# A change to a kernel

A Trainium2 kernel in raw Bass. Each change is traced through the code before it is run; then its result is given, and at the end why.

## The inputs

From the reference program:

~~~python
kernel_name = 'mk_dlrm_tower_d1_rec_r8_039e06'
~~~

The reference program's inputs, by name, type and shape:

~~~text
dense_ctx: float32 [512, 16]
ids: int32 [512, 32]
tbl_0: float32 [125000, 64]
tbl_1: float32 [1000, 64]
tbl_2: float32 [1250, 64]
tbl_3: float32 [125000, 64]
tbl_4: float32 [12500, 64]
tbl_5: float32 [1000, 64]
tbl_6: float32 [1000, 64]
tbl_7: float32 [1250, 64]
tbl_8: float32 [12500, 64]
tbl_9: float32 [1250, 64]
tbl_10: float32 [1250, 64]
tbl_11: float32 [125000, 64]
tbl_12: float32 [1250, 64]
tbl_13: float32 [1250, 64]
tbl_14: float32 [1000, 64]
tbl_15: float32 [1250, 64]
tbl_16: float32 [12500, 64]
tbl_17: float32 [1000, 64]
tbl_18: float32 [1000, 64]
tbl_19: float32 [1250, 64]
tbl_20: float32 [1000, 64]
tbl_21: float32 [12500, 64]
tbl_22: float32 [1250, 64]
tbl_23: float32 [12500, 64]
tbl_24: float32 [12500, 64]
tbl_25: float32 [1250, 64]
tbl_26: float32 [1250, 64]
tbl_27: float32 [1000, 64]
tbl_28: float32 [12500, 64]
tbl_29: float32 [1250, 64]
tbl_30: float32 [1250, 64]
tbl_31: float32 [1000, 64]
W_top1: float32 [272, 512]
b_top1: float32 [512]
W_top2: float32 [512, 256]
b_top2: float32 [256]
W_top3: float32 [256, 1]
L0_rec_W0: float32 [128, 1024]
L0_rec_b0: float32 [128]
L0_rec_W1: float32 [128, 4096]
L0_rec_b1: float32 [128]
~~~

## The kernel

This version passes the check below.

~~~python
from contextlib import ExitStack
import numpy as np
import concourse.bass as bass
from concourse import mybir
B, F, DE, H = 512, 32, 64, 128
P = 128
NC = B // P
HF = F // 2
NS = HF // 2
NX = HF * HF
NBK = 2 * NS
BW = HF + 4
NP = NBK * BW
NQ = 4
CW = NP // NQ
TB = HF + 1
NT = NBK // NQ * TB
NN = NT + 1
BP = P // 2
KB = 4
NK = BP // KB
NJ = NK // 2
KP = 2 * KB
XW = HF + NS
PPS = 2
F1, F2 = 512, 256
DC = 16
NG = 8
NDT = (NN + 3) // 4
VORDER = [*[("cross", m) for m in range(HF, F)], *[("near", m) for m in range(HF)],
          *[("cross", m) for m in range(HF)], *[("near", m) for m in range(HF, F)]]
DSTART = (0, 2, 4, 7, 9, 11, 13, 16, NDT)
WARM = 10
XPAIR = {j: j - 1 for j in range(1, NG)}
TILES = {1: (10, 9, 9, 9, 9, 9), 2: (10, 10, 10, 9, 9, 9), 3: (10, 10, 10, 9, 9, 9)}
AHEAD, BEHIND = (10, 8, 8), 12
GFIELDS = (5, 4, 4, 4, 4, 4, 4, 3)
LAYER = {6: "h1", 7: "h2"}
def gather_group(f):
    return max(f - 1, 0) // 4
def coefficient_groups(j):
    return range(DSTART[j], DSTART[j + 1])
def bank_uses():
    uses = [(("x", 0, g), 4 + g % 2) for g in range(NG)]
    for j in range(NJ):
        uses += [(("d", 0, n), 5 + n % 2) for n in coefficient_groups(j)]
        if j in XPAIR:
            uses.append((("x", 1, XPAIR[j]), 4))
    later = [("x", 1, NG - 1)]
    for c in range(1, NC):
        for j in range(NJ):
            if j in LAYER:
                later.append((LAYER[j], c - 1, 0))
            if c < NC - 1 and j in XPAIR:
                later.append(("x", c + 1, XPAIR[j]))
        later.append(("y", c - 1, 0))
        if c < NC - 1:
            later.append(("x", c + 1, NG - 1))
    return uses + [(use, 4 + i % 2) for i, use in enumerate(later)]
def build(nc, ids, tables, near_a, near_b, cross_a, cross_b, w1t, w0z, b0, b1, ctxt, wt1, bt1, wt2, bt2, wt3, out):
    f32, i32 = mybir.dt.float32, mybir.dt.int32
    ALU, ACT = mybir.AluOpType, mybir.ActivationFunctionType
    with ExitStack() as ctx:
        def sb(name, shape, dt=f32):
            return ctx.enter_context(nc.sbuf_tensor(name, shape, dt))
        def sem(name):
            return ctx.enter_context(nc.semaphore(name))
        xt_n, u_n = BP * 2 * XW, CW * P
        U_AT = 2 * xt_n
        D_AT = U_AT + u_n
        MAIN_N = U_AT + 2 * u_n
        main = sb("main", [P, MAIN_N])
        XT = main[:, 0:U_AT].rearrange("p (c b m) -> p c b m", c=2, m=2 * XW)
        U = main[:, U_AT:MAIN_N].rearrange("p (c n h b) -> p c n h b", c=2, h=2, b=BP)
        W1T = main[:, U_AT:U_AT + F * H].rearrange("p (m o) -> p m o", m=F)
        near_at = U_AT + F * H
        NEAR, NEAR_B = [main[:, near_at + i * NQ * NN:near_at + (i + 1) * NQ * NN].rearrange("p (q n) -> p q n", q=NQ)
                        for i in range(2)]
        cross_at = near_at + 2 * NQ * NN
        CROSS, CROSS_B = [main[:, cross_at + i * NX:cross_at + (i + 1) * NX] for i in range(2)]
        assert cross_at + 2 * NX <= D_AT and NN <= CW
        D = main[:, D_AT:D_AT + NN * P].rearrange("p (n q m) -> p n q m", q=NQ, m=F)
        coef = sb("coef", [P, NN * H])
        DT = coef[:, :].rearrange("p (n o) -> p n o", o=H)
        FX = coef[:, 0:F * NX].rearrange("p (m n) -> p m n", m=F)
        def in_main(at, dims):
            return bass.AP(main[:, 0:1].tensor, at, [[MAIN_N, P]] + dims)
        def in_fx(at, dims):
            return bass.AP(coef[:, 0:1].tensor, at, [[NN * H, P]] + dims)
        PP = sb("PP", [P, PPS, KP, NP])
        W0Z = sb("W0Z", [P, 8, H])
        ZT = sb("ZT", [P, 2, P])
        XG = sb("XG", [P, F + 1, DE])
        WT1, WT1C, WT2 = sb("WT1", [P, 2, F1]), sb("WT1C", [P, F1]), sb("WT2", [P, 4, F2])
        H1, H2, Y = sb("H1", [P, 4, P]), sb("H2", [P, 2, P]), sb("Y", [1, B])
        CTX = sb("CTX", [P, B])
        ident = sb("ident", [P, P])
        idx = sb("idx", [P, NC, F], i32)
        b0s, b1s = sb("b0s", [P, 1]), sb("b1s", [P, 1])
        b64 = sb("b64", [P, 2])
        bt1s, bt2s, wt3s = sb("bt1s", [P, 4]), sb("bt2s", [P, 2]), sb("wt3s", [P, 2])
        psum = ctx.enter_context(nc.psum_tensor("psum", [P, 8, 512], f32))
        bank = [psum[:, i, :] for i in range(8)]
        XP = bank[7][:, 0:KP * F].rearrange("p (b m) -> p b m", m=F)
        def in_xp(at, dims):
            return bass.AP(psum[:, 0, 0:1].tensor, 7 * 512 + at, [[8 * 512, P]] + dims)
        ids_in, cross_in, near_in, small_in = sem("ids_in"), sem("cross_in"), sem("near_in"), sem("small_in")
        w1_in = [sem(f"w1_in{i}") for i in range(8)]
        w0z_in, mlp_in = sem("w0z_in"), sem("mlp_in")
        id_zero, id_done = sem("id_zero"), sem("id_done")
        gathered = [sem(f"gathered{i}") for i in range(NG)]
        zeroed, padded = sem("zeroed"), sem("padded")
        cross_sum, near_sum, b_sum = sem("cross_sum"), sem("near_sum"), sem("b_sum")
        v_mm, v_ev = sem("v_mm"), sem("v_ev")
        moved = sem("moved")
        dt_mm = sem("dt_mm")
        pair_act, pair_dve = sem("pair_act"), sem("pair_dve")
        x_mm = sem("x_mm")
        xt_full, wrapped = sem("xt_full"), sem("wrapped")
        pp_ready, e_ready, xp_ready = sem("pp_ready"), sem("e_ready"), sem("xp_ready")
        t_mm, u_ev = sem("t_mm"), sem("u_ev")
        z_mm, z_ev = sem("z_mm"), sem("z_ev")
        h1_mm, h1_ev, h2_mm, h2_ev = sem("h1_mm"), sem("h1_ev"), sem("h2_mm"), sem("h2_ev")
        y_mm, y_ev, out_done = sem("y_mm"), sem("y_ev"), sem("out_done")
        pair_uses = bank_uses()
        pair_bank, pair_out, pair_before, last_use, counts = {}, {}, {}, {}, {pair_act: 0, pair_dve: 0}
        for use, to in pair_uses:
            by = pair_dve if use[0] == "d" and use[2] % 2 else pair_act
            counts[by] += 1
            pair_bank[use] = to
            pair_out[use] = by, counts[by]
            if to in last_use:
                pair_before[use] = last_use[to]
            last_use[to] = use
        def coefficient_slot(n):
            return coef[:, 4 * n * H:min(4 * n + 4, NN) * H]
        block = ctx.enter_context(nc.Block())
        @block.sync
        def _(sp):
            sp.dma_start(idx[:, :, :], ids).then_inc(ids_in, 16)
            sp.dma_start(CROSS, cross_a).then_inc(cross_in, 16)
            sp.dma_start(CROSS_B, cross_b).then_inc(cross_in, 16)
            for i in (4, 5, 6, 7, 0, 1, 2, 3):
                sp.dma_start(W1T[:, 4 * i:4 * i + 4, :], w1t[:, 4 * i:4 * i + 4, :]).then_inc(w1_in[i], 16)
            sp.dma_start(W0Z[:, :, :], w0z).then_inc(w0z_in, 16)
            sp.dma_start(WT1[:, :, :], wt1[0:2 * P, :].rearrange("(k p) n -> p k n", p=P)).then_inc(mlp_in, 16)
            sp.wait_ge(padded, 2)
            sp.dma_start(WT1C[0:DC, :], wt1[2 * P:, :]).then_inc(mlp_in, 16)
            sp.dma_start(WT2[:, :, :], wt2.rearrange("(k p) n -> p k n", p=P)).then_inc(mlp_in, 16)
            sp.wait_ge(y_ev, 1)
            sp.dma_start(out.rearrange("b o -> o b"), Y[:, :]).then_inc(out_done, 16)
            sp.wait_ge(out_done, 16)
        @block.gpsimd
        def _(pool):
            pool.memset(ident[:, :], 0.0).then_inc(id_zero, 1)
            pool.wait_ge(id_zero, 1)
            pool.affine_select(out=ident[:, :], in_=ident[:, :], compare_op=ALU.not_equal, fill=1.0, base=0,
                               pattern=[[-1, P]], channel_multiplier=1).then_inc(id_done, 1)
            pool.wait_ge(ids_in, 16)
            for c in range(NC):
                if c:
                    pool.wait_ge(wrapped, c)
                for f in range(F):
                    g = gather_group(f)
                    if c and f == sum(GFIELDS[:g]):
                        pool.wait_ge(gathered[g], 16 * GFIELDS[g] * c)
                    if c and f % 4 == 0:
                        pool.wait_ge(x_mm, NG * (c - 1) + f // 4 + 1)
                    pool.indirect_dma_start(
                        out=XG[:, f, :], out_offset=None, in_=tables[f],
                        in_offset=bass.IndirectOffsetOnAxis(ap=idx[:, c, f:f + 1], axis=0),
                    ).then_inc(gathered[g], 16)
        @block.vector
        def _(dve):
            v = nc.vector
            v.memset(CTX[:, :], 0.0).then_inc(padded, 1)
            v.memset(WT1C[:, :], 0.0).then_inc(padded, 1)
            dve.wait_ge(cross_in, 32)
            v.tensor_tensor(CROSS, CROSS, CROSS_B, ALU.add).then_inc(cross_sum, 1)
            ends = PP[:, :, :, :].rearrange("p s b (n w) -> p (s b) n w", w=BW)
            v.memset(ends[:, :, 0:1, BW - 1], 1.0).then_inc(zeroed, 1)
            v.memset(ends[:, :, 1:NBK, BW - 1], 0.0).then_inc(zeroed, 1)
            v.memset(NEAR[:, 1:NQ, NT:NN], 0.0).then_inc(zeroed, 1)
            dve.wait_ge(near_in, 48)
            for q, n in ((0, HF), (1, 0)):
                v.tensor_tensor(NEAR[:, q::2, n:NT], NEAR[:, q::2, n:NT], NEAR_B[:, q::2, n:NT], ALU.add).then_inc(near_sum, 1)
            dve.wait_ge(small_in, 96)
            v.tensor_scalar_mul(b64[:, 0:1], b0s[:, :], float(DE)).then_inc(b_sum, 1)
            v.tensor_scalar_mul(b64[:, 1:2], b1s[:, :], float(DE)).then_inc(b_sum, 1)
            def move(half, second):
                m0, base = (0, HF * NX) if half else (HF, 0)
                turn = 1 if half else -1
                for s in range(1 if second else 0, NS + 1):
                    if s == NS:
                        parts = (0, 4), (4, NS)
                    else:
                        cut = HF - s if half else s
                        parts = (0, cut), (cut, HF)
                    for j0, j1 in parts:
                        if j1 == j0:
                            continue
                        if s == NS:
                            q, n, step = 2 * half + j0 // 4, HF, TB
                        else:
                            q, n, step = 2 * half + s // 4, s % 4 * TB + j0, 1
                        d = in_main(D_AT + n * P + q * F + m0, [[step * P, j1 - j0], [1, HF]])
                        other = (j0 + turn * s) % HF
                        off = base + (other * NX + j0 * HF if second else j0 * NX + other * HF)
                        last = v.tensor_tensor(d, d, in_fx(off, [[NX + HF, j1 - j0], [1, HF]]), ALU.add)
                        if (s, j1) == (NS, NS):
                            last.then_inc(moved, 1)
                        yield
            def moves(half):
                yield from move(half, False)
                dve.wait_ge(moved, 3 - 2 * half)
                yield from move(half, True)
            def wrap_field(c):
                dve.wait_ge(gathered[0], 16 * GFIELDS[0] * (c + 1))
                v.tensor_copy(XG[:, F, :], XG[:, 0, :]).then_inc(wrapped, 1)
            def coefficients_out(n):
                if pair_out["d", 0, n][0] is pair_dve:
                    dve.wait_ge(dt_mm, n + 1)
                    slot = coefficient_slot(n)
                    v.tensor_copy(slot, bank[pair_bank["d", 0, n]][:, 0:slot.shape[1]]).then_inc(pair_dve, 1)
            dve.wait_ge(v_ev, F)
            for _ in moves(1):
                pass
            wrap_field(0)
            dve.wait_ge(v_ev, 2 * F)
            for _ in moves(0):
                pass
            def repeat(c, b0, b1):
                if b0 == 0:
                    dve.wait_ge(*pair_out["x", c, NG - 1])
                at = (c % 2) * xt_n + b0 * 2 * XW
                v.tensor_copy(in_main(at, [[2 * XW, b1 - b0], [NS + F, 2], [1, NS]]),
                              in_main(at + HF, [[2 * XW, b1 - b0], [NS, 2], [1, NS]])).then_inc(xt_full, 1)
                dve.wait_ge(xt_full, 2 * c + (1 if b0 == 0 else 2))
            def products(c, j):
                n = NJ * c + j
                if n >= PPS:
                    dve.wait_ge(t_mm, 2 * (n - PPS + 1))
                dve.wait_ge(xp_ready, n + 1)
                pp = PP[:, n % PPS].rearrange("p b (s w) -> p b s w", w=BW)
                parts = 1 if j else 2
                nb = KP // parts
                for i in range(parts):
                    lo = nb * i
                    x0 = (c % 2) * xt_n + (KP * j + lo) * 2 * XW + NS
                    for g in range(2):
                        at = x0 + g * HF
                        v.tensor_tensor(pp[:, lo:lo + nb, g * NS:(g + 1) * NS, 0:HF],
                                        in_xp(lo * F + g * HF, [[F, nb], [0, NS], [1, HF]]),
                                        in_main(at, [[2 * XW, nb], [2 * g - 1, NS], [1, HF]]), ALU.mult)
                    x = XT[:, c % 2, KP * j + lo:KP * j + lo + nb, NS:NS + F].rearrange("p b (g m) -> p b g m", g=2)
                    v.tensor_tensor(pp[:, lo:lo + nb, :, HF].rearrange("p b (g m) -> p b g m", g=2),
                                    XP[:, lo:lo + nb, :].rearrange("p b (g m) -> p b g m", g=2)[:, :, :, 0:NS],
                                    x[:, :, :, NS:HF], ALU.mult).then_inc(pp_ready, 2 // parts)
            for c in range(NC):
                repeat(c, 0, KP)
                for j in range(NJ):
                    products(c, j)
                    if j == 0:
                        repeat(c, KP, BP)
                    if c == 0 and j:
                        for n in coefficient_groups(j - 1):
                            coefficients_out(n)
                    if j == NJ - 3 and c < NC - 1:
                        wrap_field(c + 1)
                if c == 0:
                    for n in coefficient_groups(NJ - 1):
                        coefficients_out(n)
            for k in (1, 3):
                dve.wait_ge(h1_mm, 4 * (NC - 1) + k + 1)
                v.tensor_scalar(H1[:, k, :], bank[k][:, 0:P], bt1s[:, k:k + 1], 0.0, ALU.add, ALU.max).then_inc(h1_ev, 1)
            dve.wait_ge(h2_mm, 2 * NC)
            v.tensor_scalar(H2[:, 1, :], bank[5][:, 0:P], bt2s[:, 1:2], 0.0, ALU.add, ALU.max).then_inc(h2_ev, 1)
        @block.scalar
        def _(act):
            a = nc.scalar
            def copy(dst, src):
                return a.activation(dst, src, ACT.Copy)
            act.dma_start(NEAR[:, 0, NT:NN], b0).then_inc(near_in, 16)
            for dst, src in ((b0s[:, :], b0), (b1s[:, :], b1), (bt1s[:, :], bt1), (bt2s[:, :], bt2), (wt3s[:, :], wt3)):
                act.dma_start(dst, src).then_inc(small_in, 16)
            for dst, src in ((NEAR[:, :, 0:NT], near_a), (NEAR_B[:, :, 0:NT], near_b)):
                act.dma_start(dst, src).then_inc(near_in, 16)
            act.wait_ge(padded, 2)
            act.dma_start(CTX[0:DC, :], ctxt).then_inc(small_in, 16)
            for n, (what, m) in enumerate(VORDER):
                act.wait_ge(v_mm, n + 1)
                src = bank[n % 4]
                if what == "near":
                    copy(D[:, :, :, m].rearrange("p n q -> p q n"),
                         src[:, 0:NQ * NN].rearrange("p (q n) -> p q n", q=NQ)).then_inc(v_ev, 1)
                elif m < HF:
                    copy(FX[:, m, :], src[:, 0:NX]).then_inc(v_ev, 1)
                else:
                    copy(FX[:, m, :].rearrange("p (j a) -> p a j", a=HF),
                         src[:, 0:NX].rearrange("p (a j) -> p a j", a=HF)).then_inc(v_ev, 1)
            def dt_out(n):
                if pair_out["d", 0, n][0] is pair_act:
                    act.wait_ge(dt_mm, n + 1)
                    slot = coefficient_slot(n)
                    copy(slot, bank[pair_bank["d", 0, n]][:, 0:slot.shape[1]]).then_inc(pair_act, 1)
            def x_out(c, g):
                act.wait_ge(x_mm, NG * c + g + 1)
                src = bank[pair_bank["x", c, g]].rearrange("p (m b) -> p b m", m=4)
                xt = XT[:, c % 2]
                at = NS + 4 * g
                copy(xt[0:64, :, at:at + 4], src[0:64, 0:BP, :])
                n = 4 if g < NG - 1 else 3
                last = copy(xt[64:128, :, at + 1:at + 1 + n], src[64:128, BP:P, 0:n])
                if n == 3:
                    last = copy(xt[64:128, :, NS:NS + 1], src[64:128, BP:P, 3:4])
                last.then_inc(pair_act, 1)
            def x_copy(n):
                c, j = divmod(n, NJ)
                act.wait_ge(*pair_out["x", c, NG - 1])
                act.wait_ge(x_mm, NG * (c + 1))
                if n:
                    act.wait_ge(pp_ready, 2 * n)
                copy(XP, XT[:, c % 2, KP * j:KP * j + KP, NS:NS + F]).then_inc(xp_ready, 1)
            def e_columns(n):
                c, j = divmod(n, NJ)
                act.wait_ge(*pair_out["x", c, NG - 1])
                if n >= PPS:
                    act.wait_ge(t_mm, 2 * (n - PPS + 1))
                copy(PP[:, n % PPS].rearrange("p b (s w) -> p b s w", w=BW)[:, :, :, HF + 1:HF + 3],
                     XT[:, c % 2, KP * j:KP * j + KP, NS:NS + F].rearrange("p b (s w) -> p b s w", w=2)).then_inc(e_ready, 1)
            for g in range(NG):
                x_out(0, g)
            x_copy(0)
            e_columns(0)
            e_columns(1)
            x_copy(1)
            act.wait_ge(b_sum, 2)
            def moments_out(c, k):
                n = NK * c + k
                act.wait_ge(t_mm, n + 1)
                if c == 1 and k == 0:
                    act.wait_ge(dt_mm, NDT)
                if c >= 2 and k == 0:
                    act.wait_ge(z_mm, c - 1)
                copy(U[:, c % 2, :, :, KB * k:KB * k + KB].rearrange("p n h i -> p h n i"),
                     psum[:, 2 * (n % 2):2 * (n % 2) + 2, 0:KB * CW].rearrange("p h (i n) -> p h n i", i=KB)).then_inc(u_ev, 1)
            def z_out(c):
                act.wait_ge(z_mm, c + 1)
                a.activation(ZT[:, 1, :], bank[6][:, 0:P], ACT.Identity, bias=b64[:, 1:2]).then_inc(z_ev, 1)
                a.activation(ZT[:, 0, :], bank[6][:, P:2 * P], ACT.Identity, bias=b64[:, 0:1]).then_inc(z_ev, 1)
            def layer_out(c, layer):
                src = bank[pair_bank[layer, c, 0]]
                if layer == "h1":
                    act.wait_ge(h1_mm, 4 * (c + 1))
                    for k in range(4):
                        last = a.activation(H1[:, k, :], src[:, k * P:k * P + P], ACT.Relu, bias=bt1s[:, k:k + 1])
                elif layer == "h2":
                    act.wait_ge(h2_mm, 2 * (c + 1))
                    for n in range(2):
                        last = a.activation(H2[:, n, :], src[:, n * P:n * P + P], ACT.Relu, bias=bt2s[:, n:n + 1])
                else:
                    act.wait_ge(y_mm, c + 1)
                    last = copy(Y[:, P * c:P * c + P], src[0:1, 0:P])
                last.then_inc(pair_act, 1)
            for c in range(NC):
                for j in range(NJ):
                    moments_out(c, 2 * j)
                    moments_out(c, 2 * j + 1)
                    if j < NJ - 2:
                        x_copy(NJ * c + j + 2)
                        e_columns(NJ * c + j + 2)
                    if c == 0:
                        for n in coefficient_groups(j):
                            dt_out(n)
                    elif j in LAYER:
                        layer_out(c - 1, LAYER[j])
                    if c and j == 5:
                        z_out(c - 1)
                    if c < NC - 1 and j in XPAIR:
                        x_out(c + 1, XPAIR[j])
                if c:
                    layer_out(c - 1, "y")
                if c < NC - 1:
                    x_out(c + 1, NG - 1)
                    x_copy(NJ * (c + 1))
                    e_columns(NJ * (c + 1))
                    e_columns(NJ * (c + 1) + 1)
                    x_copy(NJ * (c + 1) + 1)
            z_out(NC - 1)
            for k in (0, 2):
                act.wait_ge(h1_mm, 4 * (NC - 1) + k + 1)
                a.activation(H1[:, k, :], bank[k][:, 0:P], ACT.Relu, bias=bt1s[:, k:k + 1]).then_inc(h1_ev, 1)
            act.wait_ge(h2_mm, 2 * (NC - 1) + 1)
            a.activation(H2[:, 0, :], bank[4][:, 0:P], ACT.Relu, bias=bt2s[:, 0:1]).then_inc(h2_ev, 1)
            act.wait_ge(y_mm, NC)
            copy(Y[:, B - P:B], bank[6][0:1, 0:P]).then_inc(y_ev, 1)
        @block.tensor
        def _(pe):
            mm, transpose = nc.tensor.matmul, nc.tensor.transpose
            pe.wait_ge(id_done, 1)
            for _ in range(WARM):
                mm(bank[7][:, 0:P], ident[:, :], ident[:, :], start=True, stop=True)
            for n, (what, m) in enumerate(VORDER):
                if n == 0:
                    pe.wait_ge(cross_sum, 1)
                if n == HF:
                    pe.wait_ge(near_sum, 2)
                    pe.wait_ge(zeroed, 3)
                if n < F and m % 4 == 0:
                    pe.wait_ge(w1_in[m // 4], 16)
                if n >= 4:
                    pe.wait_ge(v_ev, n - 3)
                pairs = CROSS if what == "cross" else NEAR.rearrange("p q n -> p (q n)")
                mm(bank[n % 4][:, 0:pairs.shape[1]], W1T[:, m, :], pairs, start=True, stop=True).then_inc(v_mm, 1)
            def coefficients(n):
                if ("d", 0, n) in pair_before:
                    pe.wait_ge(*pair_out[pair_before["d", 0, n]])
                if n == 0:
                    pe.wait_ge(moved, 4)
                to = bank[pair_bank["d", 0, n]]
                for i in range(min(4, NN - 4 * n)):
                    last = transpose(to[:, i * P:(i + 1) * P], D[:, 4 * n + i].rearrange("p q m -> p (q m)"), ident[:, :])
                last.then_inc(dt_mm, 1)
            def x_group(c, g):
                pe.wait_ge(gathered[g], 16 * GFIELDS[g] * (c + 1))
                if g == NG - 1:
                    pe.wait_ge(wrapped, c + 1)
                if (use := ("x", c, g)) in pair_before:
                    pe.wait_ge(*pair_out[pair_before[use]])
                for i in range(4):
                    last = transpose(bank[pair_bank[use]][:, i * P:(i + 1) * P],
                                     XG[:, 4 * g + i:4 * g + i + 2, :].rearrange("p f d -> p (f d)"), ident[:, :])
                last.then_inc(x_mm, 1)
            for g in range(NG):
                x_group(0, g)
            def moments(c, k):
                n = NK * c + k
                pe.wait_ge(pp_ready, n + 1)
                if k % 2 == 0:
                    pe.wait_ge(e_ready, n // 2 + 1)
                if n == 0:
                    pe.wait_ge(v_ev, 2 * F)
                if n >= 2:
                    pe.wait_ge(u_ev, n - 1)
                for i in range(KB):
                    for q in range(NQ):
                        for h in range(2):
                            lo = BP * h
                            last = mm(bank[2 * (n % 2) + h][F * q:F * q + F, i * CW:i * CW + CW],
                                      XT[lo:lo + BP, c % 2, KB * k + i, NS:NS + F],
                                      PP[lo:lo + BP, n // 2 % PPS, k % 2 * KB + i, q * CW:q * CW + CW], start=True, stop=True)
                last.then_inc(t_mm, 1)
            def contract(c):
                if c:
                    pe.wait_ge(z_ev, 2 * c)
                z1, z0 = bank[6][:, 0:P], bank[6][:, P:2 * P]
                pe.wait_ge(u_ev, NK * (c + 1))
                if c == 0:
                    pe.wait_ge(w0z_in, 16)
                    pe.wait_ge(*pair_out["d", 0, NDT - 2])
                    pe.wait_ge(*pair_out["d", 0, NDT - 1])
                for n in range(8):
                    mm(z0, W0Z[:, n, :], U[:, c % 2, n // 2 * BW + TB + n % 2].rearrange("p h b -> p (h b)"),
                       start=n == 0, stop=n == 7)
                    yield
                for n in range(NN):
                    at = n // TB * BW + n % TB if n < NT else BW - 1
                    last = mm(z1, DT[:, n, :], U[:, c % 2, at].rearrange("p h b -> p (h b)"), start=n == 0, stop=n == NN - 1)
                    if n == NN - 1:
                        last.then_inc(z_mm, 1)
                    yield
            def context(c, k, to):
                mm(to, WT1C[:, k * P:k * P + P], CTX[:, P * c:P * c + P], start=True, stop=False)
            def layer_1(k, to):
                cols = slice(k * P, (k + 1) * P)
                mm(to, WT1[:, 0, cols], ZT[:, 0, :], start=False, stop=False)
                mm(to, WT1[:, 1, cols], ZT[:, 1, :], start=False, stop=True).then_inc(h1_mm, 1)
            def layer_2(n, to):
                for k in range(4):
                    last = mm(to, WT2[:, k, n * P:(n + 1) * P], H1[:, k, :], start=k == 0, stop=k == 3)
                last.then_inc(h2_mm, 1)
            def layer_3(to):
                for k in range(2):
                    last = mm(to, wt3s[:, k:k + 1], H2[:, k, :], start=k == 0, stop=k == 1)
                last.then_inc(y_mm, 1)
            def layers(c, layer):
                to = bank[pair_bank[layer, c, 0]]
                pe.wait_ge(*pair_out[pair_before[layer, c, 0]])
                if layer == "h1":
                    pe.wait_ge(z_ev, 2 * (c + 1))
                    pe.wait_ge(mlp_in, 48)
                    for k in range(4):
                        context(c, k, to[:, k * P:k * P + P])
                        layer_1(k, to[:, k * P:k * P + P])
                elif layer == "h2":
                    pe.wait_ge(*pair_out["h1", c, 0])
                    for n in range(2):
                        layer_2(n, to[:, n * P:n * P + P])
                else:
                    pe.wait_ge(*pair_out["h2", c, 0])
                    layer_3(to[0:1, 0:P])
            tiles = iter(())
            for c in range(NC):
                for j in range(NJ):
                    moments(c, 2 * j)
                    moments(c, 2 * j + 1)
                    for _ in range(TILES[c][j] if c and j < len(TILES[c]) else 0):
                        next(tiles)
                    if c == 0:
                        for n in coefficient_groups(j):
                            coefficients(n)
                    elif j in LAYER:
                        layers(c - 1, LAYER[j])
                    if c < NC - 1 and j in XPAIR:
                        x_group(c + 1, XPAIR[j])
                tiles = contract(c)
                if c < NC - 1:
                    for _ in range(AHEAD[c]):
                        next(tiles)
                if c:
                    layers(c - 1, "y")
                if c < NC - 1:
                    x_group(c + 1, NG - 1)
                    for _ in range(BEHIND):
                        next(tiles)
            for _ in tiles:
                pass
            pe.wait_ge(u_ev, NK * NC)
            for k in range(4):
                context(NC - 1, k, bank[k][:, 0:P])
            pe.wait_ge(z_ev, 2 * NC)
            for k in range(4):
                layer_1(k, bank[k][:, 0:P])
            pe.wait_ge(h1_ev, 4)
            for n in range(2):
                layer_2(n, bank[4 + n][:, 0:P])
            pe.wait_ge(h2_ev, 2)
            layer_3(bank[6][0:1, 0:P])
def kernel(**inputs):
    import concourse.bacc as bacc
    from concourse.bass_utils import run_bass_kernel_spmd
    a = {n: np.asarray(x) for n, x in inputs.items()}
    w0 = a["L0_rec_W0"].reshape(H, F, F)
    i, j = [], []
    for q in range(NQ):
        g = q // 2
        for block in range(4):
            s = 4 * (q % 2) + block
            for n, shift in [(n, s) for n in range(HF)] + [(s, NS)]:
                i.append(HF * g + n)
                j.append(HF * g + (n + (shift if g else -shift)) % HF)
    arrays = {
        "ids": a["ids"].reshape(NC, P, F).transpose(1, 0, 2),
        **{f"tbl_{f}": a[f"tbl_{f}"] for f in range(F)},
        "near_a": w0[:, i, j].reshape(H, NQ, NT), "near_b": w0[:, j, i].reshape(H, NQ, NT),
        "cross_a": w0[:, :HF, HF:].reshape(H, NX), "cross_b": w0[:, HF:, :HF].transpose(0, 2, 1).reshape(H, NX),
        "w1t": a["L0_rec_W1"].reshape(H, F, H).transpose(2, 1, 0),
        "w0z": w0.reshape(H, F, 4, 8).transpose(2, 1, 3, 0).reshape(P, 8, H),
        "b0": a["L0_rec_b0"].reshape(H, 1), "b1": a["L0_rec_b1"].reshape(H, 1),
        "ctxt": a["dense_ctx"].T, "wt1": a["W_top1"], "bt1": a["b_top1"].reshape(4, P).T,
        "wt2": a["W_top2"], "bt2": a["b_top2"].reshape(2, P).T, "wt3": a["W_top3"].reshape(2, P).T,
    }
    arrays = {n: np.ascontiguousarray(x) for n, x in arrays.items()}
    nc = bacc.Bacc("TRN2", target_bir_lowering=False, num_devices=1)
    d = {n: nc.dram_tensor(f"in_{n}", x.shape, mybir.dt.from_np(x.dtype), kind="ExternalInput").ap()
         for n, x in arrays.items()}
    out = nc.dram_tensor("out", (B, 1), mybir.dt.float32, kind="ExternalOutput").ap()
    build(nc, d["ids"], [d[f"tbl_{f}"] for f in range(F)], d["near_a"], d["near_b"], d["cross_a"], d["cross_b"],
          d["w1t"], d["w0z"], d["b0"], d["b1"], d["ctxt"], d["wt1"], d["bt1"], d["wt2"], d["bt2"], d["wt3"], out)
    r = run_bass_kernel_spmd(nc, [{f"in_{n}": x for n, x in arrays.items()}], core_ids=[0])
    return r.results[0]["out"]
~~~

## The check

Each version is built for the chip and then run in the instruction-level simulator with its race detector on. The run must end, and the outputs must be finite and agree with the reference within bounds. A version can fail by a data race, a semaphore race, a deadlock, NaN or inf, wrong values, a read of memory that it has not written, or a refusal by the build. The simulator fills memory that was never written with NaN and refuses most reads of bytes that still belong to an earlier tile. The race detector takes semaphore waits and drains, with what follows from them, as order. Queue order serves between TensorE's matmuls and transposes, except in the row-tile case below; on another engine it does not order a compute instruction's write after an earlier compute instruction's read, whatever the distance. It also counts as data races, when nothing orders them, two engines on one PSUM bank and 32-partition quadrant, reads included; two matmuls from different row tiles of one tiling mode into one bank and quadrant; and two Pool instructions in which different Q7 cores both read or both write the same 16 partitions, the cores being counted from each operand's start partition. A wait on an engine's compute instruction covers its earlier compute instructions. Most reads of SBUF or PSUM bytes last written under another tensor's name are refused, padding included.

## Change 1, to the kernel above

~~~diff
--- before.py
+++ after.py
@@ -25,19 +25,17 @@
 PPS = 2
 F1, F2 = 512, 256
 DC = 16
-NG = 8
+NG = 4
 NDT = (NN + 3) // 4
 VORDER = [*[("cross", m) for m in range(HF, F)], *[("near", m) for m in range(HF)],
           *[("cross", m) for m in range(HF)], *[("near", m) for m in range(HF, F)]]
 DSTART = (0, 2, 4, 7, 9, 11, 13, 16, NDT)
 WARM = 10
-XPAIR = {j: j - 1 for j in range(1, NG)}
+XPAIR = {1: 0, 3: 1, 5: 2}
 TILES = {1: (10, 9, 9, 9, 9, 9), 2: (10, 10, 10, 9, 9, 9), 3: (10, 10, 10, 9, 9, 9)}
 AHEAD, BEHIND = (10, 8, 8), 12
-GFIELDS = (5, 4, 4, 4, 4, 4, 4, 3)
+XFIELDS = F // NG
 LAYER = {6: "h1", 7: "h2"}
-def gather_group(f):
-    return max(f - 1, 0) // 4
 def coefficient_groups(j):
     return range(DSTART[j], DSTART[j + 1])
 def bank_uses():
@@ -90,7 +88,7 @@
         PP = sb("PP", [P, PPS, KP, NP])
         W0Z = sb("W0Z", [P, 8, H])
         ZT = sb("ZT", [P, 2, P])
-        XG = sb("XG", [P, F + 1, DE])
+        XG = sb("XG", [P, F, DE])
         WT1, WT1C, WT2 = sb("WT1", [P, 2, F1]), sb("WT1C", [P, F1]), sb("WT2", [P, 4, F2])
         H1, H2, Y = sb("H1", [P, 4, P]), sb("H2", [P, 2, P]), sb("Y", [1, B])
         CTX = sb("CTX", [P, B])
@@ -115,8 +113,8 @@
         moved = sem("moved")
         dt_mm = sem("dt_mm")
         pair_act, pair_dve = sem("pair_act"), sem("pair_dve")
-        x_mm = sem("x_mm")
-        xt_full, wrapped = sem("xt_full"), sem("wrapped")
+        x_mm, x_act, x_dve = sem("x_mm"), sem("x_act"), sem("x_dve")
+        xt_full = sem("xt_full")
         pp_ready, e_ready, xp_ready = sem("pp_ready"), sem("e_ready"), sem("xp_ready")
         t_mm, u_ev = sem("t_mm"), sem("u_ev")
         z_mm, z_ev = sem("z_mm"), sem("z_ev")
@@ -125,13 +123,28 @@
         pair_uses = bank_uses()
         pair_bank, pair_out, pair_before, last_use, counts = {}, {}, {}, {}, {pair_act: 0, pair_dve: 0}
         for use, to in pair_uses:
-            by = pair_dve if use[0] == "d" and use[2] % 2 else pair_act
-            counts[by] += 1
             pair_bank[use] = to
-            pair_out[use] = by, counts[by]
+            if use[0] == "x":
+                _, c, g = use
+                pair_out[use] = [(x_act, NG * c + g + 1)] + ([(x_dve, NG * (c - 1) + g + 1)] if c else [])
+            else:
+                by = pair_dve if use[0] == "d" and use[2] % 2 else pair_act
+                counts[by] += 1
+                pair_out[use] = [(by, counts[by])]
             if to in last_use:
                 pair_before[use] = last_use[to]
             last_use[to] = use
+        def x_out(engine, copy, c, g, p):
+            engine.wait_ge(x_mm, NG * c + g + 1)
+            src = bank[pair_bank["x", c, g]][BP * p:BP * p + BP, :].rearrange("d (i b) -> d b i", i=4)
+            at = NS + XFIELDS * g + p
+            for h in range(2):
+                rows = slice(BP * h, BP * h + BP)
+                last = copy(XT[rows, c % 2, :, at:at + XFIELDS - 1:2], src[:, rows, :])
+            return last
+        def wait_out(engine, use):
+            for done, count in pair_out[use]:
+                engine.wait_ge(done, count)
         def coefficient_slot(n):
             return coef[:, 4 * n * H:min(4 * n + 4, NN) * H]
         block = ctx.enter_context(nc.Block())
@@ -158,14 +171,11 @@
                                pattern=[[-1, P]], channel_multiplier=1).then_inc(id_done, 1)
             pool.wait_ge(ids_in, 16)
             for c in range(NC):
-                if c:
-                    pool.wait_ge(wrapped, c)
                 for f in range(F):
-                    g = gather_group(f)
-                    if c and f == sum(GFIELDS[:g]):
-                        pool.wait_ge(gathered[g], 16 * GFIELDS[g] * c)
-                    if c and f % 4 == 0:
-                        pool.wait_ge(x_mm, NG * (c - 1) + f // 4 + 1)
+                    g = f // XFIELDS
+                    if c and f % XFIELDS == 0:
+                        pool.wait_ge(gathered[g], 16 * XFIELDS * c)
+                        pool.wait_ge(x_mm, NG * (c - 1) + g + 1)
                     pool.indirect_dma_start(
                         out=XG[:, f, :], out_offset=None, in_=tables[f],
                         in_offset=bass.IndirectOffsetOnAxis(ap=idx[:, c, f:f + 1], axis=0),
@@ -214,24 +224,20 @@
                 yield from move(half, False)
                 dve.wait_ge(moved, 3 - 2 * half)
                 yield from move(half, True)
-            def wrap_field(c):
-                dve.wait_ge(gathered[0], 16 * GFIELDS[0] * (c + 1))
-                v.tensor_copy(XG[:, F, :], XG[:, 0, :]).then_inc(wrapped, 1)
             def coefficients_out(n):
-                if pair_out["d", 0, n][0] is pair_dve:
+                if pair_out["d", 0, n][0][0] is pair_dve:
                     dve.wait_ge(dt_mm, n + 1)
                     slot = coefficient_slot(n)
                     v.tensor_copy(slot, bank[pair_bank["d", 0, n]][:, 0:slot.shape[1]]).then_inc(pair_dve, 1)
             dve.wait_ge(v_ev, F)
             for _ in moves(1):
                 pass
-            wrap_field(0)
             dve.wait_ge(v_ev, 2 * F)
             for _ in moves(0):
                 pass
             def repeat(c, b0, b1):
                 if b0 == 0:
-                    dve.wait_ge(*pair_out["x", c, NG - 1])
+                    wait_out(dve, ("x", c, NG - 1))
                 at = (c % 2) * xt_n + b0 * 2 * XW
                 v.tensor_copy(in_main(at, [[2 * XW, b1 - b0], [NS + F, 2], [1, NS]]),
                               in_main(at + HF, [[2 * XW, b1 - b0], [NS, 2], [1, NS]])).then_inc(xt_full, 1)
@@ -257,6 +263,8 @@
                                     XP[:, lo:lo + nb, :].rearrange("p b (g m) -> p b g m", g=2)[:, :, :, 0:NS],
                                     x[:, :, :, NS:HF], ALU.mult).then_inc(pp_ready, 2 // parts)
             for c in range(NC):
+                if c:
+                    x_out(dve, v.tensor_copy, c, NG - 1, 1).then_inc(x_dve, 1)
                 repeat(c, 0, KP)
                 for j in range(NJ):
                     products(c, j)
@@ -265,8 +273,8 @@
                     if c == 0 and j:
                         for n in coefficient_groups(j - 1):
                             coefficients_out(n)
-                    if j == NJ - 3 and c < NC - 1:
-                        wrap_field(c + 1)
+                    if c < NC - 1 and j - 2 in XPAIR:
+                        x_out(dve, v.tensor_copy, c + 1, XPAIR[j - 2], 1).then_inc(x_dve, 1)
                 if c == 0:
                     for n in coefficient_groups(NJ - 1):
                         coefficients_out(n)
@@ -299,37 +307,27 @@
                     copy(FX[:, m, :].rearrange("p (j a) -> p a j", a=HF),
                          src[:, 0:NX].rearrange("p (a j) -> p a j", a=HF)).then_inc(v_ev, 1)
             def dt_out(n):
-                if pair_out["d", 0, n][0] is pair_act:
+                if pair_out["d", 0, n][0][0] is pair_act:
                     act.wait_ge(dt_mm, n + 1)
                     slot = coefficient_slot(n)
                     copy(slot, bank[pair_bank["d", 0, n]][:, 0:slot.shape[1]]).then_inc(pair_act, 1)
-            def x_out(c, g):
-                act.wait_ge(x_mm, NG * c + g + 1)
-                src = bank[pair_bank["x", c, g]].rearrange("p (m b) -> p b m", m=4)
-                xt = XT[:, c % 2]
-                at = NS + 4 * g
-                copy(xt[0:64, :, at:at + 4], src[0:64, 0:BP, :])
-                n = 4 if g < NG - 1 else 3
-                last = copy(xt[64:128, :, at + 1:at + 1 + n], src[64:128, BP:P, 0:n])
-                if n == 3:
-                    last = copy(xt[64:128, :, NS:NS + 1], src[64:128, BP:P, 3:4])
-                last.then_inc(pair_act, 1)
             def x_copy(n):
                 c, j = divmod(n, NJ)
-                act.wait_ge(*pair_out["x", c, NG - 1])
+                wait_out(act, ("x", c, NG - 1))
                 act.wait_ge(x_mm, NG * (c + 1))
                 if n:
                     act.wait_ge(pp_ready, 2 * n)
                 copy(XP, XT[:, c % 2, KP * j:KP * j + KP, NS:NS + F]).then_inc(xp_ready, 1)
             def e_columns(n):
                 c, j = divmod(n, NJ)
-                act.wait_ge(*pair_out["x", c, NG - 1])
+                wait_out(act, ("x", c, NG - 1))
                 if n >= PPS:
                     act.wait_ge(t_mm, 2 * (n - PPS + 1))
                 copy(PP[:, n % PPS].rearrange("p b (s w) -> p b s w", w=BW)[:, :, :, HF + 1:HF + 3],
                      XT[:, c % 2, KP * j:KP * j + KP, NS:NS + F].rearrange("p b (s w) -> p b s w", w=2)).then_inc(e_ready, 1)
             for g in range(NG):
-                x_out(0, g)
+                x_out(act, copy, 0, g, 0)
+                x_out(act, copy, 0, g, 1).then_inc(x_act, 1)
             x_copy(0)
             e_columns(0)
             e_columns(1)
@@ -377,11 +375,11 @@
                     if c and j == 5:
                         z_out(c - 1)
                     if c < NC - 1 and j in XPAIR:
-                        x_out(c + 1, XPAIR[j])
+                        x_out(act, copy, c + 1, XPAIR[j], 0).then_inc(x_act, 1)
                 if c:
                     layer_out(c - 1, "y")
                 if c < NC - 1:
-                    x_out(c + 1, NG - 1)
+                    x_out(act, copy, c + 1, NG - 1, 0).then_inc(x_act, 1)
                     x_copy(NJ * (c + 1))
                     e_columns(NJ * (c + 1))
                     e_columns(NJ * (c + 1) + 1)
@@ -414,7 +412,7 @@
                 mm(bank[n % 4][:, 0:pairs.shape[1]], W1T[:, m, :], pairs, start=True, stop=True).then_inc(v_mm, 1)
             def coefficients(n):
                 if ("d", 0, n) in pair_before:
-                    pe.wait_ge(*pair_out[pair_before["d", 0, n]])
+                    wait_out(pe, pair_before["d", 0, n])
                 if n == 0:
                     pe.wait_ge(moved, 4)
                 to = bank[pair_bank["d", 0, n]]
@@ -422,14 +420,13 @@
                     last = transpose(to[:, i * P:(i + 1) * P], D[:, 4 * n + i].rearrange("p q m -> p (q m)"), ident[:, :])
                 last.then_inc(dt_mm, 1)
             def x_group(c, g):
-                pe.wait_ge(gathered[g], 16 * GFIELDS[g] * (c + 1))
-                if g == NG - 1:
-                    pe.wait_ge(wrapped, c + 1)
+                pe.wait_ge(gathered[g], 16 * XFIELDS * (c + 1))
                 if (use := ("x", c, g)) in pair_before:
-                    pe.wait_ge(*pair_out[pair_before[use]])
+                    wait_out(pe, pair_before[use])
                 for i in range(4):
+                    f = XFIELDS * g + 2 * i
                     last = transpose(bank[pair_bank[use]][:, i * P:(i + 1) * P],
-                                     XG[:, 4 * g + i:4 * g + i + 2, :].rearrange("p f d -> p (f d)"), ident[:, :])
+                                     XG[:, f:f + 2, :].rearrange("p f d -> p (f d)"), ident[:, :])
                 last.then_inc(x_mm, 1)
             for g in range(NG):
                 x_group(0, g)
@@ -457,8 +454,8 @@
                 pe.wait_ge(u_ev, NK * (c + 1))
                 if c == 0:
                     pe.wait_ge(w0z_in, 16)
-                    pe.wait_ge(*pair_out["d", 0, NDT - 2])
-                    pe.wait_ge(*pair_out["d", 0, NDT - 1])
+                    wait_out(pe, ("d", 0, NDT - 2))
+                    wait_out(pe, ("d", 0, NDT - 1))
                 for n in range(8):
                     mm(z0, W0Z[:, n, :], U[:, c % 2, n // 2 * BW + TB + n % 2].rearrange("p h b -> p (h b)"),
                        start=n == 0, stop=n == 7)
@@ -485,7 +482,7 @@
                 last.then_inc(y_mm, 1)
             def layers(c, layer):
                 to = bank[pair_bank[layer, c, 0]]
-                pe.wait_ge(*pair_out[pair_before[layer, c, 0]])
+                wait_out(pe, pair_before[layer, c, 0])
                 if layer == "h1":
                     pe.wait_ge(z_ev, 2 * (c + 1))
                     pe.wait_ge(mlp_in, 48)
@@ -493,11 +490,11 @@
                         context(c, k, to[:, k * P:k * P + P])
                         layer_1(k, to[:, k * P:k * P + P])
                 elif layer == "h2":
-                    pe.wait_ge(*pair_out["h1", c, 0])
+                    wait_out(pe, ("h1", c, 0))
                     for n in range(2):
                         layer_2(n, to[:, n * P:n * P + P])
                 else:
-                    pe.wait_ge(*pair_out["h2", c, 0])
+                    wait_out(pe, ("h2", c, 0))
                     layer_3(to[0:1, 0:P])
             tiles = iter(())
             for c in range(NC):
~~~

### Trace

1. The hunks in order.
 - Constants: `NG` 8→4, `XPAIR = {1: 0, 3: 1, 5: 2}`, `XFIELDS` = 8; `GFIELDS` and `gather_group` go.
 - `XG` loses its 33rd field.
 - Semaphores `x_act`, `x_dve` are added and `wrapped` is removed.
 - `pair_out` values become lists of (semaphore, count); shared `x_out` and `wait_out` appear.
 - Pool waits are regrouped.
 - DVE: `wrap_field` goes; `x_out(..., 1)` is added at chunk start and at j = 3, 5, 7.
 - ACT: does both halves for c = 0, only half 0 later.
 - PE: `wait_out` everywhere, and `x_group` transposes pairs f, f+1 with f = 8g+2i.

2. Values and shapes. Transposing `XG[:, f:f + 2, :]` puts field f on PSUM partitions 0-63 and field f+1 on 64-127, with 128 batch columns per i. `x_out` takes partitions 64p to 64p+63 as "d b i". For each h it writes `XT[rows, c % 2, :, at:at + XFIELDS - 1:2]`, with `at = NS + 8g + p`. The step selects at, +2, +4, +6, which is 4 columns and matches i = 4. Field 8g+2i+p lands at column NS+8g+2i+p. For g=3, p=1 the columns are 33, 35, 37, 39, below NS+F = 40. Batch 64h+b lands on partition group h, as in the removed code; the transposed pairs f, f+1 no longer overlap and end at field 31, so the wrapped copy of field 0 has no remaining reader. Every field and both batch halves are written.

3. Operand legality. Each copy has one PSUM input starting at 0 or 64, one SBUF output starting at 0 or 64, and 64 partitions. Dims are partition, 64, 4 on both sides, in fp32. ACT and DVE may read PSUM. The Trainium skill's VectorE page takes the input and output start quadrants separately, and its hang concerns two SBUF inputs, which these copies do not have. The skill does not forbid moving from one half of the partitions to the other.

4. Do ACT and DVE collide in one bank? For c ≥ 1 ACT reads half 0 (quadrants 0, 1) and DVE reads half 1 (quadrants 2, 3) of the same bank, possibly together. The PSUM page of the Trainium skill says different quadrants of one bank run clean. Each waits on `x_mm`, so the transposes have finished.

5. Semaphore counts. ACT increments `x_act` for (0,0..3), giving 1..4, then groups 0, 1, 2 at j = 1, 3, 5 and group 3 at the chunk end, giving 4c+g+1. DVE increments `x_dve` for (1,0), (1,1), (1,2) at j = 3, 5, 7 of c = 0 and (1,3) at the start of c = 1: 1, 2, 3, 4. This equals NG*(c-1)+g+1, and it ends at 12 for (3,3). `pair_act` now counts only even d groups and the layers, in ACT program order h1, h2, y. One engine increments each of these semaphores.

6. Bank reuse. Chunk 0: x(0,0..3) take 4, 5, 4, 5; x(1,0), x(1,1), x(1,2) take 4. The later list alternates:
 - x(1,3)→4, x(2,0)→5, x(2,1)→4, x(2,2)→5, h1(0)→4, h2(0)→5, y(0)→4, x(2,3)→5;
 - x(3,0)→4, x(3,1)→5, x(3,2)→4, h1(1)→5, h2(1)→4, y(1)→5, x(3,3)→4;
 - h1(2)→5, h2(2)→4, y(2)→5.

 PE's issue order is the same. Each reuse calls `wait_out` on the preceding use, both counts for an x of c ≥ 1. At the tail, `layer_2` writes banks 4 and 5 after `h1_ev` 4, whose ACT increments follow `layer_out(2, "y")` and whose DVE increments follow all DVE reads.

7. Can the new DVE waits close a cycle? First trip: PE at c=0, j=3 needs `x_dve` 1 for x(1,1). DVE gives it after `products(0,3)`, the group-2 coefficients and `x_mm` ≥ 5. `products(0,3)` needs `t_mm` 4 and `xp_ready` 4, both from earlier rounds, and `x_mm` 5 was issued at PE j=1. At j=5, x(1,2) needs `x_dve` 2, from DVE j=5, which needs `x_mm` 6 from PE j=3. x(1,3) needs `x_dve` 3, from DVE j=7, needing `x_mm` 7 from PE j=5.

 Middle trip: h1(0) at c=1, j=6 needs `x_dve` 6, given at DVE j=5. h2(0) at j=7 needs `x_dve` 7, given after `products(1,7)`, which PE's own `moments` at j=7 already requires. DVE's `x_out(1, 3)` at chunk start waits for `x_mm` 8, issued after AHEAD tiles that need `u_ev` 16 and the last coefficients; ACT and DVE copy those before leaving c=0. Last trip: h2(1) needs `x_dve` 11, from DVE j=7 of c=2, with `x_mm` 15 from PE j=5. No cycle appears.

8. Are XT overwrites ordered? `x_out(c+1, g)` reuses the slot of chunk c-1. Both engines wait on `x_mm` for a group PE issues no earlier than j=1 of chunk c. By then PE has waited `pp_ready` and `e_ready` past all of chunk c-1. That covers DVE's product reads, including DVE's own read-then-write, which queue order would not, and ACT's `e_columns` reads. ACT's `x_copy` reads are covered because DVE waits `xp_ready` before `pp_ready`. PE's own matmul reads precede `x_mm`.

9. Are new XT bytes visible before reading? `repeat` runs `wait_out` on group 3, so DVE has `x_act` 4c+4 and its own `x_dve` 4c; earlier groups follow by engine order. `x_copy` and `e_columns` wait on both. `moments` waits `pp_ready`, which follows them. ACT and DVE write alternate columns of a row unordered, but the byte sets are disjoint. `e_columns` and `products` already interleave columns of `PP` in the same manner, so a stride-blind overlap test would have flagged those as well.

10. Gathers. Each `gathered[g]` receives 8×16 = 128 per chunk; PE waits 128(c+1). Pool restarts a group only after its full 128c and after `x_mm` of 4(c-1)+g+1, which ends PE's reads of those fields. No later increment can fill an earlier wait. With `wrapped` gone, DVE no longer reads XG, so PE is its only reader.

11. Leftover names: no use of `GFIELDS`, `wrapped` or `gather_group` remains; the starred `pair_out` waits are replaced, and both `[0][0] is` tests match the list form. TILES[1] sums to 55, and with 10+12 gives 77 = 8+69, untouched.

12. Forecast: no fault was found. The riskiest access is DVE reading the upper half of an x bank while ACT reads the lower, followed by PE's reuse. It closes by quadrant separation and `for done, count in pair_out[use]: engine.wait_ge(done, count)`. The remaining doubt is a missed ordering edge.

Verdict before the run: it passes the check (chance of passing: 88 in 100).

### Result

The version passed the check. It also gave the right result on a Trainium2 chip.

## Why change 1 passed

A near version failed with a data race:

~~~text
PsumBankConflict: PSUM bank conflict (core 0): DVE READ(psum) and the earlier Activation READ(psum) both use PSUM bank 4, partitions 0-31, and nothing orders them: the earlier instruction is Activation instruction #104 and engine DVE is only synchronized with Activation instructions through #103.
Prior Instruction I-1028 : ACT Activation wait:S[x_mm]>=5 out=[dt.float32@main_set+3080:[[26624, 64], [48, 64], [2, 4]]] in=[dt.float32@psum_set+2048:[[4096, 64], [1, 64], [128, 4]], 0, 1, 0] func=ActivationFunctionType.Copy 
[cut]
~~~

From that version to this one:

~~~diff
--- before.py
+++ after.py
@@ -135,10 +135,10 @@
                 pair_before[use] = last_use[to]
             last_use[to] = use
-        def x_out(engine, copy, c, g, h):
+        def x_out(engine, copy, c, g, p):
             engine.wait_ge(x_mm, NG * c + g + 1)
-            rows = slice(BP * h, BP * h + BP)
-            for p in range(2):
-                src = bank[pair_bank["x", c, g]][BP * p:BP * p + BP, :].rearrange("d (i b) -> d b i", i=4)
-                at = NS + XFIELDS * g + p
+            src = bank[pair_bank["x", c, g]][BP * p:BP * p + BP, :].rearrange("d (i b) -> d b i", i=4)
+            at = NS + XFIELDS * g + p
+            for h in range(2):
+                rows = slice(BP * h, BP * h + BP)
                 last = copy(XT[rows, c % 2, :, at:at + XFIELDS - 1:2], src[:, rows, :])
             return last
~~~

The place most likely to break is one PSUM bank read by two engines. For c ≥ 1, ACT calls `x_out(act, copy, c + 1, XPAIR[j], 0)` and DVE calls `x_out(dve, v.tensor_copy, ..., 1)` on the same bank. Both wait only for `x_mm`, so nothing orders one read against the other.

The line that keeps it right is `src = bank[pair_bank["x", c, g]][BP * p:BP * p + BP, :]`. The last argument picks PSUM partitions: ACT reads 0-63, DVE 64-127, so no quadrant is shared. The PSUM page of the Trainium skill and the stated check agree that a conflict is per bank and 32-partition quadrant, reads included.

In the near version the argument was `h`, which picked batch columns and XT rows, while `for p in range(2)` made each engine read both partition halves. Its message shows that: DVE and Activation both read bank 4, partitions 0-31, the Activation read after `S[x_mm]>=5`, which is x(1,0), the first group that the engines share. The swap of `h` and `p` removes this.

Reuse of the bank is kept by `wait_out`, which waits for both the `x_act` and the `x_dve` counts.

The trace in hindsight. The forecast was right. Step 4 decided it: ACT on quadrants 0 and 1, DVE on 2 and 3. Step 6 closes reuse with both counts. The result settles the trace's remaining doubt about a missed edge for the simulator, and the interleaved-column question of step 9; the chip run gave right values.

Recounted: `x_act` ends at 16, `x_dve` at 12, each `gathered[g]` gains 128 per chunk, tiles 55 + 10 + 12 = 77.

To carry over. When the evacuation of one PSUM bank is split between two engines with no wait between them, check that the split falls on the PSUM partitions read, in whole 32-partition quadrants, and not on columns or destination rows.
